# Two transformer layers: latent cross-attention, then routed expert feed-forward blocks

A Trainium2 kernel in raw Bass, and a series of changes to it. Each change is traced through the code, then its result is given.

For each layer, `schedule(layer)` builds one list of steps, and every engine walks that list inside a loop over `G` = 4 groups of `BG` = 8 batches. The tensor engine fills six PSUM regions; class `Regions` counts the uses of each region from the list and turns them into waits on `filled_i` and `drained_i`. Operands are split into a high part, copied on the scalar engine, and a low part, made by a subtraction on gpsimd or the vector engine, and `split_product` forms a product as the sum of three matmuls. Attention runs over 12 tiles per batch with four `prob` slots, while gpsimd and the vector engine add up the softmax sums. Named semaphores order everything else, and a barrier clears them after each group.

## The inputs

The reference program's inputs, by name, type and shape:

~~~text
x: float32 [32, 56, 256]
ctx_512: float32 [32, 1500, 64]
L0_xattn_Wq: float32 [2048, 256]
L0_xattn_w_kc_q: float32 [16, 128, 192]
L0_xattn_w_kc_kv: float32 [16, 128, 64]
L0_xattn_W_qr: float32 [16, 192, 64]
L0_xattn_W_kr: float32 [16, 64, 64]
L0_xattn_Wo: float32 [256, 2048]
L0_ffn_gate_weight: float32 [16, 256]
L0_ffn_expert_bias: float32 [16]
L0_ffn_gate_proj: float32 [16, 128, 256]
L0_ffn_up_proj: float32 [16, 128, 256]
L0_ffn_down_proj: float32 [16, 256, 128]
L0_ffn_shared_gate: float32 [128, 256]
L0_ffn_shared_up: float32 [128, 256]
L0_ffn_shared_down: float32 [256, 128]
L1_xattn_Wq: float32 [2048, 256]
L1_xattn_w_kc_q: float32 [16, 128, 192]
L1_xattn_w_kc_kv: float32 [16, 128, 64]
L1_xattn_W_qr: float32 [16, 192, 64]
L1_xattn_W_kr: float32 [16, 64, 64]
L1_xattn_Wo: float32 [256, 2048]
L1_ffn_gate_w: float32 [8, 256]
L1_ffn_w_up: float32 [704, 256]
L1_ffn_w_gate: float32 [704, 256]
L1_ffn_w_down: float32 [256, 704]
L1_ffn_up_A: float32 [8, 16, 256]
L1_ffn_up_B: float32 [8, 704, 16]
L1_ffn_gate_A: float32 [8, 16, 256]
L1_ffn_gate_B: float32 [8, 704, 16]
L1_ffn_down_A: float32 [8, 16, 704]
L1_ffn_down_B: float32 [8, 256, 16]
~~~

## The kernel

This version passes the check below. Parts that the changes do not touch are left out, as marked.

~~~python
from contextlib import ExitStack
import concourse.bass as bass
import numpy as np
from concourse import mybir
ALU = mybir.AluOpType
ACT = mybir.ActivationFunctionType
AX = mybir.AxisListType
F32 = mybir.dt.float32
F32R = mybir.dt.float32r
B, S, L, D = 32, 56, 1500, 256
H, HK, DC, DCQ, DR = 16, 128, 64, 192, 64
BG = 8
G = B // BG
NT = BG * S
NQ = H * S
HQ = NQ // 2
LT, LP = 12, 125
LB = L // 3
KT = D // 128
HALF = DCQ // 2
NMAX = NQ // 128
NPROB = 4
POOL_TILES = 10
# ... lines 24 to 26 left out
HID = 704
MT = -(-HID // 128)
RT = NT // 112
TR = NT // RT
NEG = -3.0e38
EPS = 1e-5
WSLOT = 4
HSLOT = 3
def head_rows(t):
    return (128 * t + 127) // S
def schedule(layer):
    steps = []
    spin = [0]
    def add(kind, *key, region=None):
        steps.append((kind, key, region))
    def turn():
        spin[0] += 1
        return 3 + (spin[0] - 1) % 3
    def keys(j):
        for c in range(3):
            add("keyT", j, c, region=turn())
    def maxima(j, tiles):
        for t in tiles:
            for c in range(3):
                add("smax", j, t, c, region=turn())
    for h in range(HSLOT - 1):
        add("wsplit", h)
    add("rotate", 0)
    add("mean", 0, region=2)
    add("rope", 0)
    add("var", 0, region=5)
    add("xsplit", 0)
    add("rotate", 1)
    add("rope", 1)
    spin[0] = 0
    keys(0)
    done = 0
    ahead = 2
    for h in range(H + ahead):
        if h + HSLOT - 1 < H:
            add("wsplit", h + HSLOT - 1)
        if layer == 0:
            if h < H:
                add("qwide", h, region=h % 2)
            if 1 <= h <= H:
                add("query", h - 1, region=2)
        elif h < H:
            add("query", h, region=h % 3)
        while done < NMAX and head_rows(done) <= h - ahead:
            maxima(0, [done])
            done += 1
    maxima(0, range(done, NMAX))
    add("maxneg", 0)
    add("maxT", 0, region=turn())
    last = None
    for c in range(3):
        add("kone", 0, c)
    for j in range(BG):
        for t in range(LT):
            if t == 1 and j:
                add("kone", j, 2)
            if t in (5, 9) and j + 1 < BG:
                add("kone", j + 1, t // 4 - 1)
            add("score", j, t, region=t % 2)
            if last is not None:
                add("mix", *last)
                if last[1] == LT - 1:
                    add("context", last[0])
            last = (j, t)
            if j + 1 < BG:
                if t == 0:
                    keys(j + 1)
                if 2 <= t < NMAX + 2:
                    maxima(j + 1, [t - 2])
                if t == NMAX + 2:
                    add("maxneg", j + 1)
                if t == NMAX + 3:
                    add("maxT", j + 1, region=turn())
            if t == NMAX + 2 and j:
                add("norm", j - 1, region=turn())
            if t == 3 and j + 2 < BG:
                add("rotate", j + 2)
            if t == NMAX + 3 and j + 2 < BG:
                add("rope", j + 2)
    add("mix", *last)
    add("context", BG - 1)
    add("norm", BG - 1, region=turn())
    add("attn", region=0)
    add("mean", 1, region=2)
    add("var", 1, region=5)
    add("route", region=1)
    add("xsplit", 1)
    if layer == 0:
        for i in range(2):
            add("esplit", i)
        add("gateup", 0, region=0)
        add("cwT", region=3)
        for i in range(E0 + 1):
            if i:
                add("gateup", i, region=i % 2)
                add("down", i - 1)
                add("weight", i, region=3 + i % 2)
            if i + 2 <= E0:
                add("esplit", i + 2)
            add("hidden", i)
        add("down", E0)
    else:
        add("lora", region=0)
        add("mask", region=1)
        add("tokw", region=1)
        for m in range(MT):
            for slot in range(2):
                add("gateup", m, slot, region=slot)
            if m:
                add("down", m - 1)
        add("down", MT - 1)
        add("loradown")
    add("out")
    return steps
class Regions:
    def __init__(self, steps, filled, drained):
        self.full, self.empty, self.at, self.before = filled, drained, {}, {}
        used = [0] * len(filled)
        for kind, key, region in steps:
            if region is not None:
                self.before[kind, key] = (region, used[region])
                used[region] += 1
                self.at[kind, key] = (region, used[region])
        self.used = used
    def room(self, eng, kind, *key):
        r, n = self.before[kind, key]
        if n:
            eng.wait_ge(self.empty[r], n)
    def filled(self, kind, *key):
        r, n = self.at[kind, key]
        return self.full[r], n
    def drained(self, kind, *key):
        r, n = self.at[kind, key]
        return self.empty[r], n
    def signal_filled(self, kind, *key):
        return self.full[self.at[kind, key][0]], 1
    def signal_drained(self, kind, *key):
        return self.empty[self.at[kind, key][0]], 1
def rope_tables():
    def table(n, dim):
        inv = (1.0 / 10000.0 ** (np.arange(0, dim, 2, dtype=np.float32) / np.float32(dim))).astype(np.float32)
        f = np.arange(n, dtype=np.float32)[:, None] * inv[None, :]
        return np.repeat(np.sin(f), 2, axis=-1), np.repeat(np.cos(f), 2, axis=-1)
# ... lines 175 to 177 left out
    lay = lambda a: np.tile(a.T, (1, BG))
# ... lines 179 to 182 left out
def before_masks(n):
    return np.tril(np.ones((n, n), np.float32), -1).reshape(1, n * n)
def build_program(nc, a, scratch, out, x_mid):
    top = ExitStack()
    with top:
        def sb(name, shape, dt=F32, stack=top):
            return stack.enter_context(nc.sbuf_tensor(name, shape, dt))
        wide = [top.enter_context(nc.psum_tensor(f"wide{i}", [128, 2, 512], F32)) for i in range(2)]
        single = [top.enter_context(nc.psum_tensor(f"single{i}", [128, 512], F32)) for i in range(4)]
# ... lines 192 to 205 left out
        setup_sems = {n: top.enter_context(nc.semaphore(n)) for n in s_names}
        group_names = (
            [f"filled_{i}" for i in range(6)] + [f"drained_{i}" for i in range(6)]
            + [f"ctx_loaded_{j}" for j in range(1, BG)] + [f"weights_loaded_{i}" for i in range(WSLOT)] + [f"head_loaded_{i}" for i in range(HSLOT)] + ["ffn_loaded", "next_loaded", "stored", "rope_cos", "rope_sin", "rope_done", "keyh", "keyone",
               "centred", "squared", "std", "rstd", "normed", "qcos", "qrot", "qhigh", "mixed", "pool_sum", "dve_sum",
               "maxneg", "shift_loaded", "w_high", "w_low", "x_high", "x_low", "e_high", "e_low", "cw_high", "hid_high", "hid_low", "lora_high", "lora_low",
               "ffn_high", "ffn_low", "gate_up", "recip", "ctx_ready", "route_step", "routed", "gate_act",
               "hid_ready", "down_done", "acc_done", "lora_in", "tok_step",
               "tok_exp", "mask_ready", "lora_acc", "lora_z", "out_ready", "premix"])
        sems = {n: top.enter_context(nc.semaphore(n)) for n in group_names}
# ... lines 216 to 218 left out
        setup_range = range(min(setup_nums), max(setup_nums) + 1)
        assert len(group_range) == len(nums) and len(setup_range) == len(setup_nums)
        with nc.Block() as block:
            load = setup_sems["load"]
            @block.sync
            def _(sp):
                for dst, name in ((cosk, "cosk"), (sink, "sink")):
                    sp.dma_start(dst[:].rearrange("p a b -> p (a b)"), a[name]).then_inc(load, 16)
                sp.dma_start(ident[:], a["ident"]).then_inc(load, 16)
                for dst, name in ((tie4, "tie4"), (tie8, "tie8"), (tie16, "tie16"), (bias0, "bias")):
                    src = a[name]
                    sp.dma_start(dst[:], src.broadcast_to([TR, src.shape[1]])).then_inc(load, 16)
                sp.wait_ge(load, 7 * 16)
            @block.vector
            def _(dve):
                nc.vector.memset(ones[:], 1.0)
                nc.vector.memset(mean_w[:], 1.0 / D)
                nc.vector.memset(eps[:], EPS)
                nc.vector.memset(pick[:].bitcast(F32), 0.0).then_inc(setup_sems["setup_const"], 1)
                dve.wait_ge(setup_sems["setup_const"], 1)
                dve.wait_ge(load, 7 * 16)
                for r in (0, 32):
                    nc.vector.tensor_copy(pick[r:r + E0, :], ident[r:r + E0, r:r + E0])
# ... lines 242 to 252 left out
    def raw_weights(n, stack):
        buf = lambda name, shape: sb(f"{name}_raw{n}", shape, stack=stack)
        r = dict(wq=buf("wq", [128, H, D]), kcq=buf("kcq", [128, H, DCQ]), kckv=buf("kckv", [128, H, DC]),
                 wo=buf("wo", [128, H, D]), wqr=buf("wqr", [DR, H, DCQ]), wkr=buf("wkr", [DR, H, DC]))
        loads = [(r["wqr"][:], a[f"wqr{n}"]), (r["wkr"][:], a[f"wkr{n}"]),
                 (r["wq"][:], a[f"wq{n}"].rearrange("(h k) f -> k h f", k=HK)),
                 (r["kcq"][:], a[f"kcq{n}"].rearrange("h k q -> k h q")),
                 (r["kckv"][:], a[f"kckv{n}"].rearrange("h k d -> k h d")),
                 (r["wo"][:], a[f"wo{n}"].rearrange("(h k) f -> k h f", k=HK))]
        return r, loads
# ... lines 263 to 270 left out
        def place(item):
            kind, h, c = item
            if kind == "wvo":
                p = 64 * (h // (H // 2))
                return m["wvo"][p:p + DC, h % (H // 2), :], (p, p + DC), D
            rows, width = {"w2": (HALF, 2 * DC), "w1": (128, DCQ), "w1t": (HALF, D), "wabs": (128, 2 * DC)}[kind]
            return m[kind][:, c, h, :], (0, rows), width
        with nc.Block() as block:
            @block.sync
            def _(sp):
                for dst, src in loads + later:
                    sp.dma_start(dst, src).then_inc(load, 16)
                for k in range(2):
                    sp.wait_ge(copied[k], (len(items) + 1 - k) // 2)
                for dst, src in stores:
                    sp.dma_start(dst, src).then_inc(load, 16)
                sp.wait_ge(load, 16 * (len(loads) + len(later) + len(stores)))
# ... lines 288 to 312 left out
            def copies(eng, k, copy):
                for i, item in enumerate(items):
                    if i % 2 == k:
                        dst, (p, q), width = place(item)
                        eng.wait_ge(full, i + 1)
                        copy(dst, banks[i % 8][p:q, 0:width]).then_inc(copied[k], 1)
            @block.scalar
            def _(act):
                copies(act, 0, lambda dst, src: nc.scalar.activation(dst, src, ACT.Copy))
            @block.vector
            def _(dve):
                copies(dve, 1, nc.vector.tensor_copy)
# ... lines 325 to 341 left out
def run_layer(nc, layer, a, scratch, x_mid, out, sems, group_range, setup_sems, setup_range, sb, stack, region, mix_acc, c):
    n = str(layer)
    def buf(name, shape, dt=F32):
        return sb(name + n, shape, dt, stack=stack)
    def split_in_place(name, shape):
        with ExitStack() as first_use:
            values = sb(name + "_values" + n, shape, stack=first_use)
        return values, buf(name, shape, F32R)
    NE = E0 if layer == 0 else E1
# ... lines 351 to 451 left out
    R = Regions(steps, [sems[f"filled_{i}"] for i in range(6)], [sems[f"drained_{i}"] for i in range(6)])
    s = sems
    def kdst(j):
        return j % 2
# ... lines 456 to 471 left out
        def _(dve):
            nc.vector.memset(kones[DC:DC + 1, :].bitcast(F32), 1.0)
    nc.all_engine_barrier(sems_to_clear=setup_range)
    with nc.Fori(0, G) as g:
        with nc.Block() as block:
            @block.sync
            def _(sp):
                def weights_of(i):
                    if i >= WSLOT:
                        sp.wait_ge(s["down_done"], i - WSLOT + 1)
                    sp.dma_start(wexp_in[:, i % WSLOT, :], a["experts"][i]).then_inc(s[f"weights_loaded_{i % WSLOT}"], 16)
                sp.dma_start(raw[:, 1, :, :].rearrange("p t d -> p (t d)"), a["ctx"][BG * g + 1]).then_inc(s["ctx_loaded_1"], 16)
                def head_weights(h):
                    sem = s[f"head_loaded_{h % HSLOT}"]
                    if layer == 0:
                        sp.dma_start(w_in[:, h % HSLOT, :, :].rearrange("p k q -> p (k q)"), scratch["w1"][h]).then_inc(sem, 16)
                        sp.dma_start(w2[:, h % HSLOT, :, :].rearrange("p k q -> p (k q)"), scratch["w2"][h]).then_inc(sem, 16)
                    else:
                        sp.dma_start(w_in[:, h % HSLOT, :, :].rearrange("p k q -> p (k q)"), scratch["wabs"][h]).then_inc(sem, 16)
                for h in range(HSLOT):
                    head_weights(h)
                for kind, key, _ in steps:
                    if kind == "query" and key[0] + HSLOT < H:
                        sp.wait_ge(*R.filled("query", key[0]))
                        head_weights(key[0] + HSLOT)
                    if kind == "rope" and key[0] + 2 <= BG:
                        j = key[0] + 2
                        sp.wait_ge(s["rope_done"], key[0] + 1)
                        sem = s[f"ctx_loaded_{j}"] if j < BG else s["next_loaded"]
                        sp.dma_start(raw[:, j % 2, :, :].rearrange("p t d -> p (t d)"), a["ctx"][BG * g + j]).then_inc(sem, 16)
                    if kind == "maxT":
                        j, = key
                        sp.wait_ge(*R.drained("maxT", j))
                        sp.dma_start(qlow[DC:DC + 1, j, :].bitcast(F32), maxrow[:, j % 2, :].bitcast(F32)).then_inc(s["shift_loaded"], 16)
                    if kind == "attn":
                        sp.wait_ge(*R.filled("norm", BG - 1))
                        if layer == 0:
                            for i in range(WSLOT):
# ... lines 510 to 522 left out
            def _(pe):
                def split_product(dst, w_hi, w_lo, x_hi, x_lo, start, stop):
                    pe.matmul(dst, w_hi, x_hi, start=start, stop=False)
                    pe.matmul(dst, w_lo, x_hi, start=False, stop=False)
                    return pe.matmul(dst, w_hi, x_lo, start=False, stop=stop)
                for kind, key, reg in steps:
# ... lines 529 to 549 left out
                    elif kind == "qwide":
                        h, = key
                        if h == 0:
                            pe.wait_ge(s["x_low"], 1)
                        pe.wait_ge(s["w_low"], h + 1)
                        for half in range(2):
# ... lines 556 to 560 left out
                    elif kind == "query":
# ... lines 562 to 567 left out
                        else:
                            if h == 0:
                                pe.wait_ge(s["x_low"], 1)
                            pe.wait_ge(s["w_low"], h + 1)
                            for k in range(KT):
# ... lines 573 to 575 left out
                    elif kind == "smax":
                        j, t, b = key
                        if b == 0:
                            pe.wait_ge(*R.drained("query", head_rows(t)))
                            if t == 0:
                                for i in range(3):
# ... lines 582 to 589 left out
                    elif kind == "score":
                        j, t = key
                        if t == 0:
                            pe.wait_ge(s["shift_loaded"], 16 * (j + 1))
                            pe.wait_ge(*R.drained("query", H - 1))
                        pe.wait_ge(s["keyone"], 3 * j + t // 4 + 1)
                        cols = slice(t * LP, (t + 1) * LP)
# ... lines 597 to 603 left out
                    elif kind == "mix":
# ... lines 605 to 607 left out
                        if t == 0 and not j:
                            last = H - 1 if layer == 0 else max(h for h in range(H) if h % 3 == 2)
                            pe.wait_ge(*R.drained("query", last))
                        pe.wait_ge(*R.drained("score", j, t))
                        for half in range(2):
# ... lines 613 to 622 left out
                    elif kind == "attn":
                        pe.wait_ge(s["ctx_ready"], BG)
                        for m in range(KT):
                            for i in range(H // 2):
# ... lines 627 to 636 left out
                    elif kind == "gateup" and layer == 0:
                        i, = key
                        if i == 0:
                            pe.wait_ge(s["x_low"], 2)
                        pe.wait_ge(s["e_low"], i + 1)
                        for half in range(2):
# ... lines 643 to 668 left out
                    elif kind == "lora":
                        pe.wait_ge(s["x_low"], 2)
                        pe.wait_ge(s["ffn_low"], 2)
                        for half, name in enumerate(("upA", "gateA")):
# ... lines 673 to 689 left out
                    elif kind == "gateup":
                        m, slot = key
                        M = min(128, HID - m * 128)
# ... lines 693 to 705 left out
                    elif kind == "down":
                        m, = key
                        M = min(128, HID - m * 128)
# ... lines 709 to 727 left out
            def _(act):
                for kind, key, reg in steps:
# ... lines 730 to 736 left out
                    elif kind == "wsplit":
                        h, = key
                        act.wait_ge(s[f"head_loaded_{h % HSLOT}"], (32, 16)[layer] * (h // HSLOT + 1))
                        nc.scalar.activation(w_high[:, h % HSLOT, :, :], w_in[:, h % HSLOT, :, :], ACT.Copy).then_inc(s["w_high"], 1)
                    elif kind == "xsplit":
                        act.wait_ge(s["normed"], key[0] + 1)
                        nc.scalar.activation(x_high[:], x_n[:], ACT.Copy).then_inc(s["x_high"], 1)
                    elif kind == "esplit":
                        i, = key
# ... lines 746 to 753 left out
                    elif kind == "cwT":
                        act.wait_ge(*R.filled(kind))
                        nc.scalar.activation(cwT[0:E0, :], acc[0:E0, 0:NT], ACT.Copy).then_inc(s["cw_high"], 1)
                    elif kind == "attn" and layer == 1:
                        act.wait_ge(s["ffn_loaded"], 16 * len(ffn_loads))
                        for name in split_names:
# ... lines 760 to 770 left out
                    elif kind == "kone":
# ... lines 772 to 776 left out
                        nc.scalar.activation(kones[0:DC, cols], kparts[0:DC, kdst(j), cols].bitcast(F32), ACT.Copy).then_inc(s["keyone"], 1)
                    elif kind == "query":
                        h, = key
                        src = acc[:, 0, 0:NT] if reg < 2 else acc[:, 0:NT]
                        act.wait_ge(*R.filled(kind, *key))
                        nc.scalar.activation(qhigh[:, :, h * S:(h + 1) * S], src.rearrange("p (j s) -> p j s", j=BG), ACT.Copy)\
                            .then_inc(s["qhigh"], 1)
                    elif kind == "maxT":
                        j, = key
                        act.wait_ge(*R.filled(kind, *key))
                        if j >= 2:
                            act.wait_ge(s["shift_loaded"], 16 * (j - 1))
                        nc.scalar.activation(maxrow[:, j % 2, :], acc[0:NMAX, 0:128], ACT.Copy).then_inc(*R.signal_drained(kind, *key))
                    elif kind == "score":
                        j, t = key
                        n_ = j * LT + t
                        act.wait_ge(*R.filled(kind, *key))
                        if n_ >= NPROB:
                            act.wait_ge(s["premix"], n_ - NPROB + 1)
                            jo, to = divmod(n_ - NPROB, LT)
                            if to < POOL_TILES:
                                act.wait_ge(s["pool_sum"], (POOL_TILES - 1) * jo + max(1, to))
                            else:
                                act.wait_ge(s["dve_sum"], (LT - POOL_TILES) * jo + max(1, to - POOL_TILES))
                        nc.scalar.activation(prob[:, n_ % NPROB, :].rearrange("p (a b) -> p a b", a=2), acc[0:LP, :, 0:HQ], ACT.Exp)\
                            .then_inc(*R.signal_drained(kind, *key))
                    elif kind == "context":
# ... lines 804 to 807 left out
                        nc.scalar.activation(ctx_raw[:, j % 2, :], mix_acc[:, 0:HQ], ACT.Copy).then_inc(s["mixed"], 1)
                    elif kind == "route" and layer == 0:
                        act.wait_ge(*R.filled(kind))
                        nc.scalar.activation(rt1[:], acc[0:TR, 0, 0:RT * NE].rearrange("p (a e) -> p a e", a=RT), ACT.Exp, scale=-1.0)\
                            .then_inc(*R.signal_drained(kind))
                    elif kind == "tokw":
                        act.wait_ge(s["tok_step"], 2)
                        nc.scalar.activation(tok[:], tok[:], ACT.Exp).then_inc(s["tok_exp"], 1)
                    elif kind == "gateup" and layer == 0:
                        i, = key
                        act.wait_ge(*R.filled(kind, *key))
                        if i >= 2:
                            act.wait_ge(*R.drained(kind, i - 2))
                        nc.scalar.activation(gact[:, i % 2, :], acc[:, 0, 0:NT], ACT.Silu).then_inc(s["gate_act"], 1)
                    elif kind == "gateup":
                        m, slot = key
                        M = min(128, HID - m * 128)
                        if slot == 0:
                            act.wait_ge(*R.filled(kind, *key))
                            gate_src = acc[0:M, 0, 0:NT]
                        else:
                            act.wait_ge(*R.drained(kind, *key))
                            gate_src = gate_up[0:M, 0, :]
                        if m:
                            act.wait_ge(s["hid_ready"], 2 * (m - 1) + slot + 1)
                        nc.scalar.activation(sact[0:M, slot, :], gate_src, ACT.Silu).then_inc(s["gate_act"], 1)
            @block.gpsimd
            def _(pool):
                for kind, key, reg in steps:
                    if kind == "wsplit":
                        h, = key
                        w_slot = w_low[:, h % HSLOT, :, :]
                        pool.wait_ge(s["w_high"], h + 1)
                        nc.gpsimd.tensor_tensor(w_slot, w_in[:, h % HSLOT, :, :], w_high[:, h % HSLOT, :, :].bitcast(F32), ALU.subtract).then_inc(s["w_low"], 1)
                    elif kind == "esplit":
                        i, = key
                        w_slot = wexp_low[:, i % WSLOT, :]
                        pool.wait_ge(s["e_high"], i + 1)
                        nc.gpsimd.tensor_tensor(w_slot, wexp_in[:, i % WSLOT, :], wexp_high[:, i % WSLOT, :].bitcast(F32), ALU.subtract).then_inc(s["e_low"], 1)
                    elif kind == "attn" and layer == 1:
                        for i, name in enumerate(split_names):
                            pool.wait_ge(s["ffn_high"], i + 1)
                            nc.gpsimd.tensor_tensor(w[name][:], w[name + "_in"][:], w[name + "_high"][:].bitcast(F32), ALU.subtract)\
                                .then_inc(s["ffn_low"], 1)
                    elif kind == "rotate":
                        j, = key
                        if j:
                            pool.wait_ge(s["rope_done"], j)
                        if 1 <= j:
                            pool.wait_ge(s[f"ctx_loaded_{j}"], 16)
                        r = raw[:, j % 2, :, :]
                        hd = DC // 2
                        nc.gpsimd.tensor_tensor(rope_s[:, :, 0:hd], r[:, :, hd:DC], c["sink"][:, :, 0:hd], ALU.mult).then_inc(s["rope_sin"], 1)
                        nc.gpsimd.tensor_tensor(rope_s[:, :, hd:DC], r[:, :, 0:hd], c["sink"][:, :, hd:DC], ALU.mult).then_inc(s["rope_sin"], 1)
                    elif kind == "qwide":
                        h, = key
                        pool.wait_ge(s["qcos"], h + 1)
                        pool.wait_ge(*R.drained("qwide", h))
                        if h >= 2:
                            pool.wait_ge(*R.filled("query", h - 2))
                        for half in range(2):
                            nc.gpsimd.tensor_tensor(qr[:, h % 2, half, :], qa[:, h % 2, half, :], qb[:, h % 2, 1 - half, :], ALU.add)\
                                .then_inc(s["qrot"], 1)
                    elif kind == "mix":
                        j, t = key
                        if 1 <= t < POOL_TILES:
                            pool.wait_ge(*R.drained("score", j, t))
                            n_ = j * LT + t
                            dst = sum_pool[:, j % 2, :]
                            if t == 1:
                                if j >= 2:
                                    pool.wait_ge(s["dve_sum"], (LT - POOL_TILES) * (j - 1))
                                first_in = prob[:, (n_ - 1) % NPROB, :]
                            else:
                                pool.wait_ge(s["pool_sum"], (POOL_TILES - 1) * j + t - 1)
                                first_in = dst
                            nc.gpsimd.tensor_tensor(dst, first_in, prob[:, n_ % NPROB, :], ALU.add).then_inc(s["pool_sum"], 1)
                    elif kind == "gateup" and layer == 1 and key[1] == 1:
                        m, _ = key
                        M = min(128, HID - m * 128)
                        pool.wait_ge(s["hid_ready"], 2 * (m + 1))
                        if m >= 2:
                            pool.wait_ge(s["down_done"], m - 1)
                        nc.gpsimd.tensor_tensor(hsum[0:M, m % 2, :], hid[0:M, m % 2, 0, :], hid[0:M, m % 2, 1, :], ALU.add)\
                            .then_inc(s["acc_done"], 1)
            @block.vector
            def _(dve):
                V = nc.vector
                forks = [0]
                def then(ins):
                    forks[0] += 1
                    ins.then_inc(s["route_step"], 1)
                    dve.wait_ge(s["route_step"], forks[0])
                def ranks(v, groups, width, tie, dst):
                    shape = [TR, groups, width, width]
                    gt = cmp1[:, 0:groups * width * width].rearrange("p (g a b) -> p g a b", g=groups, a=width)
                    eq = cmp2[:, 0:groups * width * width].rearrange("p (g a b) -> p g a b", g=groups, a=width)
                    other = v.unsqueeze(2).broadcast_to(shape)
                    own = v.unsqueeze(3).broadcast_to(shape)
                    V.tensor_tensor(gt, other, own, ALU.is_gt)
                    then(V.tensor_tensor(eq, other, own, ALU.is_equal))
                    flat_eq = cmp2[:, 0:groups * width * width].rearrange("p (g x) -> p g x", g=groups)
                    then(V.tensor_tensor(flat_eq, flat_eq, tie[:].unsqueeze(1).broadcast_to([TR, groups, width * width]), ALU.mult))
                    then(V.tensor_tensor(gt, gt, eq, ALU.add))
                    then(V.tensor_reduce(dst, gt, AX.X, ALU.add))
                for kind, key, reg in steps:
                    if reg is not None:
                        acc = region[reg]
                    if kind == "rope":
                        j, = key
                        r = raw[:, j % 2, :, :]
                        if j:
                            dve.wait_ge(s[f"ctx_loaded_{j}"], 16)
                            dve.wait_ge(s["rope_done"], j)
                        V.tensor_tensor(rope_c[:], r, c["cosk"][:], ALU.mult).then_inc(s["rope_cos"], 1)
                        dve.wait_ge(s["rope_cos"], j + 1)
                        dve.wait_ge(s["rope_sin"], 2 * (j + 1))
                        if j >= 3:
                            dve.wait_ge(s["premix"], LT * (j - 2))
                        V.tensor_tensor(kv[:, j % 3, :, :], rope_c[:], rope_s[:], ALU.add).then_inc(s["rope_done"], 1)
                    elif kind == "mean":
                        src = x_in if key[0] == 0 else x_res
                        dve.wait_ge(*R.filled(kind, *key))
                        V.tensor_tensor(x_cen[:], src[:], acc[:, 0:NT].unsqueeze(1).broadcast_to([128, KT, NT]), ALU.subtract)\
                            .then_inc(*R.signal_drained(kind, *key))
                        dve.wait_ge(*R.drained(kind, *key))
                        V.tensor_tensor(x_sq[:], x_cen[:], x_cen[:], ALU.mult).then_inc(s["squared"], 1)
                    elif kind == "var":
                        dve.wait_ge(*R.drained(kind, *key))
                        V.reciprocal(x_rstd[:], x_std[:]).then_inc(s["rstd"], 1)
                        dve.wait_ge(s["rstd"], key[0] + 1)
                        if key[0]:
                            dve.wait_ge(*R.filled("query", H - 1))
                        V.tensor_tensor(x_n[:], x_cen[:], x_rstd[:].unsqueeze(1).broadcast_to([128, KT, NT]), ALU.mult).then_inc(s["normed"], 1)
                    elif kind == "keyT":
                        j, b = key
                        cols = slice(b * LB, (b + 1) * LB)
                        dve.wait_ge(s["keyh"], 3 * j + b + 1)
                        V.tensor_tensor(kparts[DC:2 * DC, kdst(j), cols], acc[0:DC, 0:LB], kparts[0:DC, kdst(j), cols].bitcast(F32), ALU.subtract)\
                            .then_inc(*R.signal_drained(kind, *key))
                    elif kind == "xsplit":
                        dve.wait_ge(s["x_high"], key[0] + 1)
                        V.tensor_tensor(x_low[:], x_n[:], x_high[:].bitcast(F32), ALU.subtract).then_inc(s["x_low"], 1)
                    elif kind == "cwT":
                        dve.wait_ge(s["cw_high"], 1)
                        V.tensor_tensor(cwT[32:32 + E0, :], acc[0:E0, 0:NT], cwT[0:E0, :].bitcast(F32), ALU.subtract).then_inc(*R.signal_drained(kind))
                    elif kind == "hidden":
                        i, = key
                        dve.wait_ge(s["hid_high"], i + 1)
                        V.tensor_tensor(hid_low[:, i % 2, :], hid[:, i % 2, :], hid_high[:, i % 2, :].bitcast(F32), ALU.subtract).then_inc(s["hid_low"], 1)
                    elif kind == "qwide":
                        h, = key
                        src = acc[0:HALF, :, 0:NT]
                        dve.wait_ge(*R.filled(kind, *key))
                        if h >= 2:
                            dve.wait_ge(s["qrot"], 2 * (h - 1))
                        V.tensor_tensor(qa[:, h % 2, :, :], src, cosq[:], ALU.mult).then_inc(s["qcos"], 1)
                        V.tensor_tensor(qb[:, h % 2, :, :], src, sinq[:], ALU.mult).then_inc(*R.signal_drained(kind, *key))
                    elif kind == "query":
                        h, = key
                        cols = slice(h * S, (h + 1) * S)
                        src = acc[0:DC, 0, 0:NT] if reg < 2 else acc[0:DC, 0:NT]
                        dve.wait_ge(s["qhigh"], h + 1)
                        V.tensor_tensor(qlow[0:DC, :, cols], src.rearrange("p (j s) -> p j s", j=BG), qhigh[0:DC, :, cols].bitcast(F32), ALU.subtract)\
                            .then_inc(*R.signal_drained(kind, *key))
                    elif kind == "smax":
                        j, t, b = key
                        dve.wait_ge(*R.filled(kind, *key))
                        V.tensor_reduce(maxpart[:, j % 2, t, b:b + 1], acc[:, 0:LB], AX.X, ALU.max).then_inc(*R.signal_drained(kind, *key))
                    elif kind == "maxneg":
                        j, = key
                        if j >= 2:
                            dve.wait_ge(*R.filled("maxT", j - 2))
                        for b in range(3):
                            dve.wait_ge(*R.drained("smax", j, NMAX - 1, b))
                        V.tensor_reduce(maxneg[:, j % 2, :], maxpart[:, j % 2, :, :], AX.X, ALU.max, negate=True).then_inc(s["maxneg"], 1)
                    elif kind == "mix":
                        j, t = key
                        if t > POOL_TILES:
# ... lines 987 to 989 left out
                            if t == POOL_TILES + 1:
                                if j:
                                    dve.wait_ge(*R.filled("norm", j - 1))
                                first_in = prob[:, (n_ - 1) % NPROB, :]
                            else:
                                dve.wait_ge(s["dve_sum"], (LT - POOL_TILES) * j + t - POOL_TILES - 1)
                                first_in = dst
# ... lines 997 to 1011 left out
                    elif kind == "attn":
                        dve.wait_ge(*R.filled(kind, *key))
                        V.tensor_tensor(x_res[:], acc[:, :, 0:NT], x_in[:], ALU.add).then_inc(*R.signal_drained(kind, *key))
                    elif kind == "route" and layer == 0:
                        then(V.memset(cwT[:].bitcast(F32), 0.0))
                        dve.wait_ge(*R.drained(kind))
# ... lines 1018 to 1030 left out
                        then(V.tensor_tensor(quad3, quads, pick, ALU.mult))
                        then(V.tensor_scalar(rg2[:], rg2[:], 1.0, -NEG, ALU.subtract, ALU.mult))
                        then(V.tensor_tensor(quad3, quad3, pick, ALU.add))
                        ranks(rt3[:], RT, E0, c["tie16"], rt4[:])
# ... lines 1035 to 1052 left out
                    elif kind == "tokw":
# ... lines 1054 to 1056 left out
                        per_batch = tokmax[:].rearrange("p (a j) -> p a j", a=2)
                        wide_max = per_batch.unsqueeze(3).broadcast_to([128, 2, BG, S])
                        V.tensor_reduce(per_batch, v, AX.X, ALU.max).then_inc(s["tok_step"], 1)
                        dve.wait_ge(s["tok_step"], 1)
                        V.tensor_tensor(t4, v, wide_max, ALU.subtract).then_inc(s["tok_step"], 1)
                        dve.wait_ge(s["tok_exp"], 1)
                        then(V.tensor_reduce(per_batch, t4, AX.X, ALU.add))
                        then(V.reciprocal(tokmax[:], tokmax[:]))
                        V.tensor_tensor(tokc[:].rearrange("p a (j s) -> p a j s", s=S), t4, wide_max, ALU.mult).then_inc(*R.signal_drained(kind))
                    elif kind == "mask":
# ... lines 1067 to 1069 left out
                        dve.wait_ge(*R.filled("lora"))
                        then(V.tensor_tensor(mask_diff[:], maskT[:, 1, :], maskT[:, 0, :], ALU.subtract))
                        for slot, chosen in enumerate((maskT[:, 0, :], mask_diff[:])):
                            for half in range(2):
                                V.scalar_tensor_tensor(out=lora_in[:, slot, half, :], in0=region[0][:, half, 0:NT], scalar=2.0,
                                                       in1=chosen, op0=ALU.mult, op1=ALU.mult)\
                                    .then_inc(*(R.signal_drained("lora") if half and slot else (s["lora_in"], 1)))
                        for slot in range(2):
                            dve.wait_ge(s["lora_high"], slot + 1)
                            V.tensor_tensor(lora_low[:, slot, :, :], lora_in[:, slot, :, :], lora_high[:, slot, :, :].bitcast(F32), ALU.subtract)\
                                .then_inc(s["lora_low"], 1)
                    elif kind == "gateup" and layer == 0:
# ... lines 1082 to 1094 left out
                    elif kind == "gateup":
                        m, slot = key
                        M = min(128, HID - m * 128)
# ... lines 1098 to 1122 left out
                    elif kind == "out":
                        dve.wait_ge(s["down_done"], E0 + 1 if layer == 0 else MT + 1)
                        for q in range(KT):
                            V.tensor_tensor(x_cen[:, q, :], region[(2, (5, 4)[layer])[q]][:, 0:NT], x_res[:, q, :], ALU.add)\
                                .then_inc(s["out_ready"], 1)
        nc.all_engine_barrier(sems_to_clear=group_range)
def kernel(**inputs):
    import concourse.bacc as bacc
    from concourse.bass_utils import run_bass_kernel_spmd
    def arr(x):
        return np.ascontiguousarray(np.asarray(x))
# ... lines 1134 to 1151 left out
    def expert(gate, up, down):
        parts = [m.T.reshape(KT, 128, I0).transpose(1, 0, 2).reshape(128, KT * I0) for m in (gate, up)]
        return np.concatenate(parts + [down.T], axis=1)
# ... lines 1155 to 1167 left out
    for name, v in d.items():
        arrays["in_" + name] = np.ascontiguousarray(v)
        aps[name] = nc.dram_tensor("in_" + name, v.shape, mybir.dt.from_np(v.dtype), kind="ExternalInput").ap()
    out = nc.dram_tensor("out_x", [G, 128, KT, NT], F32, kind="ExternalOutput").ap()
    x_mid = nc.dram_tensor("x_mid", [G + 1, 128, KT, NT], F32).ap()
    scratch = {name: nc.dram_tensor(name + "_merged", shape, F32).ap() for name, shape in (
# ... lines 1174 to 1179 left out
~~~

## The check

Each version is built for the chip and then run in the instruction-level simulator with its race detector on. The run must end, and the outputs must be finite and agree with the reference within bounds. A version can fail by a data race (a PSUM bank conflict among them), a semaphore race, a deadlock, NaN or inf, wrong values, a read of memory that it has not written, or a refusal by the build. The simulator fills memory that was never written with NaN and refuses most reads of bytes that still belong to an earlier tile.

## Change 1, to the kernel above

~~~diff
--- before.py
+++ after.py
@@ -839,6 +839,9 @@
                         w_slot = w_low[:, h % HSLOT, :, :]
                         pool.wait_ge(s["w_high"], h + 1)
                         nc.gpsimd.tensor_tensor(w_slot, w_in[:, h % HSLOT, :, :], w_high[:, h % HSLOT, :, :].bitcast(F32), ALU.subtract).then_inc(s["w_low"], 1)
+                    elif kind == "xsplit" and layer == 0 and key[0] == 1:
+                        pool.wait_ge(s["x_high"], 2)
+                        nc.gpsimd.tensor_tensor(x_low[:], x_n[:], x_high[:].bitcast(F32), ALU.subtract).then_inc(s["x_low"], 1)
                     elif kind == "esplit":
                         i, = key
                         w_slot = wexp_low[:, i % WSLOT, :]
@@ -946,8 +949,9 @@
                         V.tensor_tensor(kparts[DC:2 * DC, kdst(j), cols], acc[0:DC, 0:LB], kparts[0:DC, kdst(j), cols].bitcast(F32), ALU.subtract)\
                             .then_inc(*R.signal_drained(kind, *key))
                     elif kind == "xsplit":
-                        dve.wait_ge(s["x_high"], key[0] + 1)
-                        V.tensor_tensor(x_low[:], x_n[:], x_high[:].bitcast(F32), ALU.subtract).then_inc(s["x_low"], 1)
+                        if layer == 1 or key[0] == 0:
+                            dve.wait_ge(s["x_high"], key[0] + 1)
+                            V.tensor_tensor(x_low[:], x_n[:], x_high[:].bitcast(F32), ALU.subtract).then_inc(s["x_low"], 1)
                     elif kind == "cwT":
                         dve.wait_ge(s["cw_high"], 1)
                         V.tensor_tensor(cwT[32:32 + E0, :], acc[0:E0, 0:NT], cwT[0:E0, :].bitcast(F32), ALU.subtract).then_inc(*R.signal_drained(kind))
~~~

In layer 0, the second xsplit's subtraction into x_low moves from the vector engine to gpsimd, while every other xsplit subtraction stays on the vector engine. Two things are to be checked: whether the gpsimd write of x_low comes after every matmul read of its first contents, and whether the x_low increments, now made by two engines, reach 2 only once the second split is written.

In layer 0, qwide is the step that waits for the first contents of `x_low`: `pe.wait_ge(s["x_low"], 1)` stands before qwide 0. Query h - 1 is added one turn after its qwide, so qwide 15 precedes query 15 on the tensor engine. The Trainium skill's page "TensorE: Matmul & The Clock Gate" states that matmuls complete in program order, so `R.filled("query", H - 1)` covers all sixteen qwide steps. In var 1 the vector engine awaits that count before it writes `x_n` and raises `normed` to 2. The scalar engine's xsplit 1 waits for `normed` 2 and raises `x_high` to 2, and `pool.wait_ge(s["x_high"], 2)` follows. The gpsimd write therefore lies behind every such read.

The guard `if layer == 1 or key[0] == 0:` leaves one vector increment in layer 0, and gpsimd adds one: 1 + 1 = 2. The gpsimd increment cannot come first, because its chain runs through a qwide that needed `x_low` at 1. Gateup 0 waits for 2, so it reads only the second split. In layer 1 both increments stay on the vector engine.

Verdict: it passes the check.

Result: the version passed the check.

## Change 2, on top of change 1

~~~diff
--- before.py
+++ after.py
@@ -61,7 +61,7 @@
     spin[0] = 0
     keys(0)
     done = 0
-    ahead = 2
+    ahead = 3 if layer == 0 else 2
     for h in range(H + ahead):
         if h + HSLOT - 1 < H:
             add("wsplit", h + HSLOT - 1)
@@ -102,11 +102,10 @@
                     add("maxneg", j + 1)
                 if t == NMAX + 3:
                     add("maxT", j + 1, region=turn())
-            if t == NMAX + 2 and j:
+            if t == 1 and j:
                 add("norm", j - 1, region=turn())
-            if t == 3 and j + 2 < BG:
+            if t == NMAX + 3 and j + 2 < BG:
                 add("rotate", j + 2)
-            if t == NMAX + 3 and j + 2 < BG:
                 add("rope", j + 2)
     add("mix", *last)
     add("context", BG - 1)
@@ -114,8 +113,8 @@
     add("attn", region=0)
     add("mean", 1, region=2)
     add("var", 1, region=5)
+    add("xsplit", 1)
     add("route", region=1)
-    add("xsplit", 1)
     if layer == 0:
         for i in range(2):
             add("esplit", i)
~~~

The change sets ahead to 3 in layer 0, moves norm to t == 1 and rotate to just before rope, and puts xsplit 1 ahead of route. Two things are to be checked: whether norm for j - 1 finds its sums and its region ready at t == 1, and whether rope's wait on rope_sin can always be met with rotate queued behind gpsimd's mix steps.

At t == 0 of batch j the list holds mix (j-1, 11) and context j-1; norm j-1 now follows mix (j, 0) at t == 1. Gpsimd's nine additions for j-1 and the vector engine's mix (j-1, 11) are thus earlier steps in every stream. The vector sum is restarted only at mix (j, 11), one batch turn later, behind `dve.wait_ge(*R.filled("norm", j - 1))`. The region comes from `turn()`, and `Regions` recounts uses from the new list, so `room` awaits drains of earlier steps only.

Rotate j+2 now sits behind mix (j, 9) on gpsimd. That mix needs score (j, 9) drained, whose exponential waits for `premix` 12j + 6 and `pool_sum` 9j + 5, both from earlier tiles. Rotate itself needs `rope_done` j + 2, raised by rope j+1, and a load issued after `rope_done` j + 1. Its two increments bring `rope_sin` to 2(j + 3), which is rope's count.

With ahead 3 the last smax tile falls at turn 15 + 3 = 18, inside `range(H + ahead)`. The earlier xsplit 1 needs `normed` 2 from var 1 on the scalar engine, and its subtraction needs the `x_high` 2 that follows; neither comes from route.

Verdict: it passes the check.

Result: the version passed the check.

## Change 3, to the kernel above

~~~diff
--- before.py
+++ after.py
@@ -102,11 +102,10 @@
                     add("maxneg", j + 1)
                 if t == NMAX + 3:
                     add("maxT", j + 1, region=turn())
-            if t == NMAX + 2 and j:
+            if t == 1 and j:
                 add("norm", j - 1, region=turn())
-            if t == 3 and j + 2 < BG:
+            if t == NMAX + 3 and j + 2 < BG:
                 add("rotate", j + 2)
-            if t == NMAX + 3 and j + 2 < BG:
                 add("rope", j + 2)
     add("mix", *last)
     add("context", BG - 1)
@@ -114,8 +113,8 @@
     add("attn", region=0)
     add("mean", 1, region=2)
     add("var", 1, region=5)
+    add("xsplit", 1)
     add("route", region=1)
-    add("xsplit", 1)
     if layer == 0:
         for i in range(2):
             add("esplit", i)
~~~

The change schedules norm for the previous batch at t == 1, places rotate directly before rope at t == NMAX + 3, and adds xsplit 1 before route. Two things are to be checked: whether everything norm reads for j - 1 is complete at its new place, and whether the later rotate lets rope_sin reach rope's count without a cycle of waits through prob and pool_sum.

Context j-1, at t == 0 of batch j, writes `ctx_raw[:, j % 2, :]` for its own batch, and that slot is next written by context j+1. Mix (j-1, 11) is also at t == 0, so all sum steps of j-1 precede norm j-1 at t == 1. `sum_pool` slot (j-1) % 2 is reopened by mix (j+1, 1), which waits for `dve_sum` 2j. The vector sum is restarted at mix (j, 11), behind `R.filled("norm", j - 1)`. Norm's inputs are made before it and kept until it has run.

Rotate j+2 at t == 10 stands after mix (j, 9), the last addition gpsimd makes for batch j; its next is mix (j+1, 1). The first exponential behind that addition is score (j+1, 4), which needs `pool_sum` 9(j + 1) + 1. Rotate waits for `rope_done` j + 2 and `ctx_loaded`, which come from ropes j+1 and j, scheduled before batch j. So it runs, `rope_sin` reaches 2(j + 3), and rope j+2 proceeds.

The earlier xsplit 1 waits for `x_high` 2, which follows `normed` 2 and, through it, `R.filled("query", H - 1)`.

Verdict: it passes the check.

Result: the version passed the check.

## Change 4, on top of change 2

~~~diff
--- before.py
+++ after.py
@@ -68,8 +68,8 @@
         if layer == 0:
             if h < H:
                 add("qwide", h, region=h % 2)
-            if 1 <= h <= H:
-                add("query", h - 1, region=2)
+            if 2 <= h < H + 2:
+                add("query", h - 2, region=2)
         elif h < H:
             add("query", h, region=h % 3)
         while done < NMAX and head_rows(done) <= h - ahead:
@@ -123,8 +123,8 @@
         for i in range(E0 + 1):
             if i:
                 add("gateup", i, region=i % 2)
+                add("weight", i, region=3 + i % 2)
                 add("down", i - 1)
-                add("weight", i, region=3 + i % 2)
             if i + 2 <= E0:
                 add("esplit", i + 2)
             add("hidden", i)
~~~

In layer 0, each query step now trails its qwide by two heads instead of one, and each weight step precedes the down step of the previous expert. Two things are to be checked: whether each head_loaded count that wsplit awaits can arrive without a query step later in the scalar engine's own stream, and whether each qr slot is read by query before gpsimd refills it.

At turn h = 2 the list now reads wsplit 4, qwide 2, query 0; query 1 comes at turn 3. Wsplit 4 on the scalar engine waits for `head_loaded_1` to reach 32 * 2 = 64, and head 1 has given 32. The sync engine loads head 4 in its query 1 step, after `sp.wait_ge(*R.filled("query", key[0]))`. Region 2 is used by mean 0, query 0 and query 1, so that wait asks for `filled_2` at 3, and it stands at 2.

The tensor engine cannot fill query 1 until `drained_2` is 2, and mean 0 gave 1. The second drain is the vector engine's query 0, behind `dve.wait_ge(s["qhigh"], h + 1)`. The scalar engine raises `qhigh` in query 0, which stands after wsplit 4 in its own stream. Scalar waits for sync, sync for tensor, tensor for vector, and vector for scalar.

For the `qr` slots, gpsimd's qwide h still awaits `R.filled("query", h - 2)` before refilling slot h % 2, so no read is lost there. The weight and down steps lie far behind the stopped point, and the group never leaves the head loop.

Verdict: it deadlocks.

Result: the version deadlocked.

~~~text
DeadlockException: Deadlock detected!
simulate(): machine quiescent with 19 timeline(s) still parked — deadlock:
  core 0 I-1073: parked on SemWait { wait: SyncWait { sync_type: semaphore, id: 107, ant_name: Some("filled_2"), wait_mode: sem_ge_imm, wait_value: Some(3), wait_reg: None }, receive_overhead_ns: 0 }
  core 0 I-1294: parked on SemWait { wait: SyncWait { sync_type: semaphore, id: 113, ant_name: Some("drained_2"), wait_mode: sem_ge_imm, wait_value: Some(2), wait_reg: None }, receive_overhead_ns: 12 }
  core 0 I-3462: parked on SemWait { wait: SyncWait { sync_type: semaphore, id: 129, ant_name: Some("head_loaded_1"), wait_mode: sem_ge_imm, wait_value: Some(64), wait_reg: None }, receive_overhead_ns: 8 }
[cut]
~~~
